# A change to a kernel

A Trainium2 kernel in raw Bass. Each change is traced through the code before it is run; then its result is given, and at the end why.

## The inputs

From the reference program:

~~~python
kernel_name = 'mk_sandwich_d1_jaxref_r4_07a4d1'
_drawn_inputs = setup_inputs
def setup_inputs(seed: int=0):
    np.random.seed(seed)
    _w = jnp.asarray
    def _L0_attn_setup():
        import jax, jax.numpy as jnp
        import numpy as np
        from jax import lax
        BLOCK_LEN = 128
        NEG_INF = -1000000000.0
        key = jax.random.key(seed)
        ks = jax.random.split(key, 8)
        N, L, Dm = (2, 2048, 1024)
        W, H, dh = (256, 16, 64)
        s = lambda fan: 1.0 / np.sqrt(fan)
        return {'inputs': jax.random.normal(ks[0], (N, L, Dm), jnp.float32), 'conv_w': jax.random.normal(ks[1], (3, Dm, 3 * W), jnp.float32) * s(3 * Dm), 'conv_b': jnp.zeros((3 * W,), jnp.float32), 'wq': jax.random.normal(ks[2], (W, H, dh), jnp.float32) * s(W), 'bq': jnp.zeros((H, dh), jnp.float32), 'wk': jax.random.normal(ks[3], (W, H, dh), jnp.float32) * s(W), 'bk': jnp.zeros((H, dh), jnp.float32), 'wv': jax.random.normal(ks[4], (W, H, dh), jnp.float32) * s(W), 'bv': jnp.zeros((H, dh), jnp.float32), 'wo': jax.random.normal(ks[5], (H, dh, W), jnp.float32) * s(H * dh), 'bo': jnp.zeros((W,), jnp.float32), 'proj_w': jax.random.normal(ks[6], (W, Dm), jnp.float32) * s(W), 'proj_b': jnp.zeros((Dm,), jnp.float32)}
    _L0_attn_in = _L0_attn_setup()
    def _L0_ffn_setup():
        import jax, jax.numpy as jnp
        import numpy as np
        LORA_R = 16
        SCALE = 16.0 / np.sqrt(16.0)
        NUM_EXPERTS = 4
        TOP_K = 2
        IN_F = 1024
        OUT_F = 1024
        key = jax.random.key(seed)
        k_x, k_a, k_b, k_r = jax.random.split(key, 4)
        x = jax.random.normal(k_x, (2, 512, IN_F), dtype=jnp.float32)
        A = jax.random.normal(k_a, (NUM_EXPERTS, LORA_R, IN_F), dtype=jnp.float32) * (1.0 / np.sqrt(IN_F))
        B = jax.random.normal(k_b, (NUM_EXPERTS, OUT_F, LORA_R), dtype=jnp.float32) * 0.02
        Wr = jax.random.normal(k_r, (NUM_EXPERTS, IN_F), dtype=jnp.float32) * 0.02
        return {'x': x, 'A': A, 'B': B, 'Wr': Wr}
    _L0_ffn_in = _L0_ffn_setup()
    _d = {'L0_attn_inputs': _L0_attn_in['inputs'], 'L0_attn_conv_w': _L0_attn_in['conv_w'], 'L0_attn_conv_b': _L0_attn_in['conv_b'], 'L0_attn_wq': _L0_attn_in['wq'], 'L0_attn_bq': _L0_attn_in['bq'], 'L0_attn_wk': _L0_attn_in['wk'], 'L0_attn_bk': _L0_attn_in['bk'], 'L0_attn_wv': _L0_attn_in['wv'], 'L0_attn_bv': _L0_attn_in['bv'], 'L0_attn_wo': _L0_attn_in['wo'], 'L0_attn_bo': _L0_attn_in['bo'], 'L0_attn_proj_w': _L0_attn_in['proj_w'], 'L0_attn_proj_b': _L0_attn_in['proj_b'], 'L0_ffn_A': _L0_ffn_in['A'], 'L0_ffn_B': _L0_ffn_in['B'], 'L0_ffn_Wr': _L0_ffn_in['Wr']}
    _x0 = _d['L0_attn_inputs']
    _d['L0_attn_inputs'] = jax.random.normal(jax.random.fold_in(jax.random.key(seed), 1), (4, 512, 1024), dtype=_x0.dtype)
    del _x0
    return _d
def setup_inputs(seed=0):
    import zlib
    import numpy as np
    out = dict(_drawn_inputs(seed))
    spreads = {'L0_attn_conv_b': (0.0, 0.1),
     'L0_attn_bq': (0.0, 0.1),
     'L0_attn_bk': (0.0, 0.1),
     'L0_attn_bv': (0.0, 0.1),
     'L0_attn_bo': (0.0, 0.1),
     'L0_attn_proj_b': (0.0, 0.1)}
    factors = {}
    for name, (base, spread) in spreads.items():
        noise = np.random.default_rng([zlib.crc32(name.encode()), seed]).standard_normal(out[name].shape)
        drawn = base * np.exp(spread * noise) if base else spread * noise
        out[name] = jnp.asarray(drawn.astype(out[name].dtype))
    for name, factor in factors.items():
        out[name] = (out[name] * factor).astype(out[name].dtype)
    return out
~~~

## The kernel

This version passes the check below. Parts that the changes do not touch are left out, as marked.

~~~python
import concourse.bass as bass
from concourse import mybir
from contextlib import ExitStack
F32 = mybir.dt.float32
I32 = mybir.dt.int32
F32R = mybir.dt.float32r
ALU = mybir.AluOpType
ACT = mybir.ActivationFunctionType
AX = mybir.AxisListType
P = 128
NB, L, D = 4, 512, 1024
TB = L // P
KD = D // P
# ... lines 14 to 23 left out
E, R = 4, 16
ER = E * R
# ... lines 26 to 34 left out
HALVES = KD // HALF
SLOTS = FILT * HALVES
ALL = NC * SLOTS
RAW_SLOTS, SPLIT_SLOTS = 4, 7
SUM_LEAD = 1
SUMS = 3
LOW_ON_DVE_FIRST = {1, 2, 5, 8, 11, 12, 15, 19, 20, 21, 23, 25, 29, 35, 36, 37, 40, 42, 46, 47}
LEAD, SLOW_LEAD, KEEP_LEAD = 5, 3, 2
# ... lines 43 to 60 stand in the diff
TURNS = {3: (0, 1), 4: (2, 3), 5: (4, 5), 6: (6,), 7: (7,)}
def slot_order(b, turn):
# ... lines 63 to 67 left out
def side(b):
    if b < 0:
        return {28 + 2 * t: [("load_x", (1, t))] for t in range(TB)}
    plan = {}
# ... lines 72 to 99 left out
CHUNKS = chunk_names()
# ... lines 101 to 111 left out
LOADED = [k for k, name in enumerate(CHUNKS) if not is_summed(name) and not is_whole(k)]
# ... lines 113 to 118 left out
def low_on_dve(k):
# ... lines 120 to 122 left out
    _, b, c, j, half = name
    turn = C_ORDER.index(c)
    return turn * SLOTS + slot_order(b, turn).index((j, half)) in LOW_ON_DVE_FIRST
class Plan:
    def __init__(self):
# ... lines 128 to 130 left out
        self.bank, self.drain = {}, {}
# ... lines 132 to 134 left out
    def put(self, *stage):
        self.stages.append(stage)
        self.known.add(stage)
    def at(self, name):
        return [s[1:] for s in self.stages if s[0] == name]
    def later(self, ticks, step):
        self.pending.append((self.clock + ticks, step))
    def tick(self):
        self.clock += 1
        due = [p for p in self.pending if p[0] <= self.clock]
        self.pending = [p for p in self.pending if p[0] > self.clock]
        for _, step in due:
            step()
# ... lines 148 to 150 left out
    def take(self, use, kind, *freed):
        turns = self.turns[kind]
        n = len(turns)
        turns.append(freed)
        self.bank[use] = kind, n % 2, turns[n - 2] if n >= 2 else None
    def drained(self, use, kind):
        self.drain[use] = self.turns[kind][-2:]
    def load_chunks(self):
# ... lines 159 to 161 left out
        while self.loaded < len(LOADED):
# ... lines 163 to 166 left out
            if n >= RAW_SLOTS and CHUNKS[LOADED[n - RAW_SLOTS]][:2] == ("conv", 0):
                _, _, c, _, half = CHUNKS[LOADED[n - RAW_SLOTS]]
# ... lines 169 to 212 left out
    def conv(self, b, turn, slot):
        c = C_ORDER[turn]
        if slot == 0 and turn == 1:
            self.drained(("conv", b), "stream")
# ... lines 217 to 224 left out
        for kt in range(KW):
# ... lines 226 to 242 left out
    def project_wo(self, b, h):
        if h == 0:
            self.drained(("project_wo", b), "side")
        self.use_chunk("wo", b, h)
        self.put("project_wo", b, h)
    def project_out(self, b, kinds=("side",) * TB):
        for t, kind in enumerate(kinds):
            for n in range(2):
# ... lines 251 to 253 left out
                self.put("project_out", b, t, n)
                self.put("proj_bias", b, t, n)
    def norm2(self, b, t0, n):
        self.std("ln2", b, t0, n)
    def norm3(self, b, t0, n):
        self.std("ln3", b, t0, n)
    def lora_turn(self, b, t):
        for half in range(2):
# ... lines 262 to 270 stand in the diff
    def lora_out(self, b, t0, n, kinds=("side", "turn")):
        for t, kind in zip(range(t0, t0 + n), kinds):
            for j in range(2):
                self.take(("lora_out", b, t, j), kind, "ln4", b, t, j)
        self.put("lora_out", b, t0, n)
        self.std("ln4", b, t0, n)
    def conv_chunks(self, b, a, z):
        plan = side(b - 1)
# ... lines 279 to 283 left out
    def step(self, stage, *args):
        steps = {
            "project_out": self.project_out, "norm2": self.norm2, "norm3": self.norm3, "lora_turn": self.lora_turn,
            "lora_mid": self.lora_mid, "turn_mid": self.turn_mid, "lora_out": self.lora_out,
        }
        if stage in steps:
            steps[stage](*args)
        else:
            self.put(stage, *args)
    def make(self):
        put = self.put
# ... lines 295 to 305 left out
        for kt in range(KD):
# ... lines 307 to 315 left out
            elif kt == 0:
                self.split_chunks(1)
        put("x_hi", 0, KD - 1)
        put("x_lo", 0, KD - 1)
# ... lines 320 to 325 stand in the diff
            done = 0
# ... lines 327 to 341 stand in the diff
                    self.project_wo(b, i - LAG)
                turns, before = TURNS.get(i, ()) if more else (), TURNS.get(i - 1, ()) if more else ()
# ... lines 344 to 386 left out
                if i == 0 and b and more:
                    for t in (TB - 2, TB - 1):
                        put("load_x", b + 1, t)
                if more and i in FILL:
                    self.conv_chunks(b + 1, done, done + FILL[i])
                    done += FILL[i]
            put("finish_wo", b)
# ... lines 394 to 403 stand in the diff
        self.sem, self.count, self.raised = sem, {e: i + 1 for i, e in enumerate(events)}, 0
    def __call__(self, *event):
        return self.sem, self.count[event]
    def __contains__(self, event):
        return event in self.count
    def now(self, *event):
        self.raised += 1
        assert self.count[event] == self.raised, event
        return self.sem, 1
# ... lines 413 to 422 left out
        self.engine, self.seen = engine, {}
    def wait_ge(self, sem, value):
        if self.seen.get(sem.name, 0) < value:
            self.engine.wait_ge(sem, value)
            self.seen[sem.name] = value
def build(nc, x, conv_w, wq, wk, wv, wo, proj_w, biases, proj_b, aw, b_t, out):
    with ExitStack() as ctx:
        def sb(name, shape, dt=F32):
            return ctx.enter_context(nc.sbuf_tensor(name, shape, dt))
        def sem(name):
            return ctx.enter_context(nc.semaphore(name))
        ident = sb("ident", [P, P])
# ... lines 435 to 440 left out
        aw_sb = sb("aw_sb", [P, KD, ER + E])
# ... lines 442 to 461 left out
        o_lo = sb("o_lo", [P, L], F32R)
        po_hi = sb("po_hi", [P, KW, L], F32R)
        po_lo = sb("po_lo", [P, KW, L], F32R)
        work = [sb(f"work{t}", [P, D]) for t in range(TB)]
        y = [v[:, t, :] for t in range(TB)]
        x3_t = prob_t[:, :, :].rearrange("p g (k n) -> p (g k) n", n=P)
# ... lines 468 to 473 left out
        norms = {}
        for name in ("ln1", "ln2", "ln3", "ln4"):
            norms[name] = (sb(name + "_mv", [P, TB, 2]), sb(name + "_r", [P, TB]), sb(name + "_nmr", [P, TB]))
# ... lines 477 to 483 stand in the diff
        rank = sb("rank", [P, TB, E])
        gtop = sb("gtop", [P, TB])
# ... lines 486 to 492 stand in the diff
        conv_banks = [bank[2:4], bank[0:2]]
        banks_of = {"stream": bank[0:2], "v": bank[2:4], "turn": bank[4:6], "side": bank[6:8]}
        kept_pairs = nc.dram_tensor("kept_pairs", (len(KEPT), P, 2, CHUNK), F32, kind="Internal").ap()
        plan = Plan()
        stages, at = plan.stages, plan.at
# ... lines 498 to 512 left out
        tiles = lambda name: [(b, t) for b, t0, n in at(name) for t in range(t0, t0 + n)]
# ... lines 514 to 516 left out
        chunk_used = Signal(sem("chunk_used"), plan.over)
# ... lines 518 to 522 left out
        proj_part = Signal(sem("proj_part"), [s for s in at("project_out") if s[1] < TB - 1])
        x3_turned = Signal(sem("x3_turned"), tiles_by_half("lora_turn"))
# ... lines 525 to 530 stand in the diff
        split_high = Signal(sem("split_high"), at("split"))
        m12_out = Signal(sem("m12_out"), at("conv_out"))
        c_high = Signal(sem("c_high"), at("conv_split"))
        v_out = Signal(sem("v_out"), at("project_v"))
        q_out = Signal(sem("q_out"), [(b, h) for b, h, j in at("project_qk") if j == 0])
# ... lines 536 to 542 stand in the diff
        moe_done = Signal(sem("moe_done"), tiles("out_shift"))
        lora_high = Signal(sem("lora_high"), [(i,) for i in range(2)])
        stats_done = Signal(sem("stats_done"), [
            e for s in stages for e in {
                "x_stats": lambda b, t: [("ln1", b, t)],
                "proj_bias": lambda b, t, n: [("ln2", b, t, n)],
                "x1_stats": lambda b, t0, n: [("ln3", b, t) for t in range(t0, t0 + n)],
                "lora_out": lambda b, t0, n: [("ln4", b, t, j) for t in range(t0, t0 + n) for j in range(2)],
            }.get(s[0], lambda *a: [])(*s[1:])])
        std_steps = Signal(sem("std_steps"), [s + (i,) for s in at("std") for i in range(3 + 3 * NEWTON_STEPS + (s[0] == "ln4"))])
# ... lines 553 to 566 left out
        rtotal_done = Signal(sem("rtotal_done"), at("normalise"))
        prob_t_full = Signal(sem("prob_t_full"), heads("turn_prob"))
# ... lines 569 to 574 stand in the diff
        shifted = Signal(sem("shifted"), at("gates"))
        mid2_full = Signal(sem("mid2_full"), at("gates"))
        ln4_added = Signal(sem("ln4_added"), [(b, t, j) for b, t in tiles("out_scale") for j in range(2)])
# ... lines 578 to 583 stand in the diff
        split_low_pool = Signal(sem("split_low_pool"), [(k,) for (k,) in at("split") if not low_on_dve(k)])
        m12_summed = Signal(sem("m12_summed"), [s + (i,) for s in at("conv_out") for i in range(2)])
# ... lines 586 to 589 left out
        s_tap1 = [[sem(f"s_tap1_{i}_{h}") for h in range(HALVES)] for i in range(2)]
        s_small, s_lora = sem("s_small"), sem("s_lora")
# ... lines 592 to 595 left out
        for stage, *a in stages:
# ... lines 597 to 606 left out
            elif stage == "load_x":
                work_full.expect(s_work[a[1]], "x", *a)
            elif stage == "load_residual":
                work_full.expect(s_work[a[1]], "residual", *a)
            elif stage == "store":
                for t in (a[1], a[1] + 1):
                    stored.expect(s_out[t], a[0], t)
        x_scaled = lambda b, t: x_scaled_act(b, t) if t < TB // 2 else x_scaled_dve(b, t)
# ... lines 615 to 620 stand in the diff
        proj_done = lambda b, t, n: proj_part(b, t, n) if t < TB - 1 else chunk_used(NUMBER["proj", b, n, KW - 1])
        c_turn = lambda c: C_ORDER.index(c)
        norm_done = lambda norm, b, t: next(std_done(*s[:3]) for s in at("std") if s[:2] == (norm, b) and s[2] <= t < s[2] + s[3])
        mid_ready = lambda b, t: next(mid_t_full(*s) for s in at("turn_mid") if s[0] == b and s[1] <= t < s[1] + s[2])
# ... lines 625 to 631 stand in the diff
            def take(use):
                kind, i, freed = plan.bank[use]
                if freed:
                    w.wait_ge(*bank_free(*freed))
                return banks_of[kind][i]
            def drained(use):
                for freed in plan.drain[use]:
# ... lines 639 to 651 left out
            def turn_x(b, kt):
                w.wait_ge(*ident_steps("full"))
                dst = take(("turn_x", b, kt))
# ... lines 655 to 658 left out
            def set_up():
                w.wait_ge(s_small, 3 * 16)
            def conv(b, turn, slot):
# ... lines 662 to 671 left out
                acc = (outer_bank[:, 0:L2], inner_bank[:, 0:L2], m2_bank[:, L2:L], m3_bank[:, L2:L])[j]
# ... lines 673 to 680 left out
            def project_v(b, n, t):
                if n == 0 and t == 0:
                    w.wait_ge(*conv_added(b, NC - 2))
                acc = take(("project_v", b, n, t))
# ... lines 685 to 694 left out
            def project_qk(b, h, j):
# ... lines 696 to 698 left out
                acc = take(("project_qk", b, h, j))
# ... lines 700 to 721 left out
            def turn_prob(b, h):
                for g in range(2):
                    dst = take(("turn_prob", b, h, g))
# ... lines 725 to 728 left out
            def attend(b, h):
                acc = take(("attend", b, h))
# ... lines 731 to 747 left out
            def project_out(b, t, n):
                acc = take(("project_out", b, t, n))
                toks = slice(t * P, (t + 1) * P)
                for kt in range(KW):
                    k, wh, wl = use_chunk("proj", b, n, kt)
                    w.wait_ge(*po_low_done(b, kt))
                    ins = mm3(acc[:, :], po_hi[:, kt, toks], po_lo[:, kt, toks], wh[:, :], wl[:, :], kt == 0, kt == KW - 1)
                    if t == TB - 1:
                        ins.then_inc(*chunk_used.now(k))
# ... lines 757 to 775 stand in the diff
                for i in range(n):
                    ins = pe.transpose(dst[:, i * P:(i + 1) * P], mid2[:, t0 + i, :].bitcast(F32), ident[:, :])
                ins.then_inc(*mid_turned.now(b, t0, n))
            def lora_out(b, t0, n):
                w.wait_ge(*mid_ready(b, t0))
                w.wait_ge(*lora_low(1))
                for t in range(t0, t0 + n):
                    for j in range(2):
                        acc = take(("lora_out", b, t, j))
                        cols = slice(j * 512, (j + 1) * 512)
                        pe.matmul(acc[:, :], mid_t[:, t, :], lora_b[0][:, cols], start=True, stop=False)
                        pe.matmul(acc[:, :], mid_t[:, t, :], lora_b[1][:, cols], start=False, stop=True).then_inc(*delta.now(b, t, j))
# ... lines 788 to 794 stand in the diff
                    run[stage](*args)
        def scalar_program(act):
            w = Waits(act)
            def scale_row(norm, b, t, dst, src):
                _, rr, nmr = norms[norm]
                w.wait_ge(*norm_done(norm, b, t))
                return act.activation(dst, src, ACT.Identity, bias=nmr[:, t:t + 1], scale=rr[:, t:t + 1])
            def scale_x(b, t):
                if t < TB // 2:
                    scale_row("ln1", b, t, work[t][:, :], work[t][:, :]).then_inc(*x_scaled_act.now(b, t))
            def small_on_act():
                w.wait_ge(s_small, 3 * 16)
            def copy_x(b, kt):
                w.wait_ge(*x_turned(b, kt))
                if b or kt >= 2:
                    w.wait_ge(*filt_pool(*back(KD, b, kt, 2)))
                    w.wait_ge(*filt_dve(*back(KD, b, kt, 2)))
                dst = banks_of["turn"][plan.bank["turn_x", b, kt][1]]
                act.activation(xt[kt % 2][:, 1:L + 1], dst[:, :], ACT.Copy).then_inc(*xt_full.now(b, kt))
# ... lines 814 to 846 left out
            def conv_split(b, turn):
# ... lines 848 to 850 left out
                elif b:
                    w.wait_ge(*v_full(b - 1, 1, TB - 1))
                w.wait_ge(*conv_added(b, turn))
                act.activation(c_hi[:, c, :], conv_out, ACT.Copy).then_inc(*c_high.now(b, turn))
            def project_v(b, n, t):
# ... lines 856 to 862 stand in the diff
                    kind, i, _ = plan.bank["project_qk", b, h, j]
                    w.wait_ge(*qk_done(b, h, 0))
                    if h:
                        w.wait_ge(*scored(b, h - 1, 1))
                    act.activation(q_t[:, :], banks_of[kind][i][:, :], ACT.Identity, bias=head_bias(0, h)).then_inc(*q_out.now(b, h))
# ... lines 868 to 874 left out
            def attend(b, h):
                kind, i, _ = plan.bank["attend", b, h]
# ... lines 877 to 879 left out
                act.activation(o_hi[:, :], banks_of[kind][i][:, :], ACT.Identity, bias=head_bias(2, h)).then_inc(*o_high.now(b, h))
            def finish_wo(b):
# ... lines 882 to 890 stand in the diff
                    w.wait_ge(*x3_turned(b, t, half))
                    if t:
                        w.wait_ge(*mid_done(b, t - 1))
                    act.activation(x3_t[:, half * 4:(half + 1) * 4, :], banks_of[kind][i][:, :].rearrange("p (k n) -> p k n", n=P),
                                   ACT.Copy).then_inc(*x3_t_full.now(b, t, half))
            def gates(b, t0, n):
# ... lines 897 to 899 left out
            def turn_mid(b, t0, n):
                kind, i, _ = plan.bank["turn_mid", b, t0]
                w.wait_ge(*mid_turned(b, t0, n))
                act.activation(mid_t[:, t0:t0 + n, :], banks_of[kind][i][:, 0:n * P].rearrange("p (t n) -> p t n", n=P),
                               ACT.Copy).then_inc(*mid_t_full.now(b, t0, n))
            def out_shift(b, t0, n):
                _, _, nmr = norms["ln4"]
                for t in range(t0, t0 + n):
                    w.wait_ge(*ln4_added(b, t, 1))
                    act.activation(work[t][:, :], work[t][:, :], ACT.Identity, bias=nmr[:, t:t + 1]).then_inc(*moe_done.now(b, t))
            def store(b, t0, n):
                for t in range(t0, t0 + n):
                    w.wait_ge(*moe_done(b, t))
                    act.dma_start(out[b * TB + t], work[t][:, :]).then_inc(s_out[t], 16)
# ... lines 914 to 917 left out
                act.dma_start(kept_pairs[KEPT_AT[weights_of(CHUNKS[k])], :, :, 0:n], w_pair[i][:, :, 0:n].bitcast(F32)).then_inc(s_kept[i], 16)
            run = {
# ... lines 920 to 926 stand in the diff
                    run[stage](*args)
        def vector_program(dve):
            w = Waits(dve)
            def std(norm, b, t0, n):
                mv, rr, nmr = norms[norm]
                ts = slice(t0, t0 + n)
                r, h, u = rr[:, ts], varh[:, ts], newton[:, ts]
                step = [0]
# ... lines 935 to 961 left out
            def x_stats(b, t):
                w.wait_ge(*work_full("x", b, t))
                both_halves(t, work[t]).then_inc(*stats_done.now("ln1", b, t))
            def scale_x(b, t):
                if t >= TB // 2:
                    _, rr, nmr = norms["ln1"]
                    w.wait_ge(*norm_done("ln1", b, t))
                    dve.tensor_scalar(work[t][:, :], work[t][:, :], rr[:, t:t + 1], nmr[:, t:t + 1],
                                      ALU.mult, ALU.add).then_inc(*x_scaled_dve.now(b, t))
            def filter_x(b, kt):
# ... lines 972 to 975 left out
                if b and (b > 1 or kt):
                    w.wait_ge(*f_low(*back(KD, b, kt, 1)))
                elif b or kt >= 2:
                    w.wait_ge(*f_low(*back(KD, b, kt, 2)))
# ... lines 980 to 985 left out
            def sum_(k):
                _, b, c, j, half = CHUNKS[k]
                cols = slice(half * CHUNK, (half + 1) * CHUNK)
                src = raw_of(k)
                if j == 3:
# ... lines 991 to 996 left out
                    dve.tensor_tensor(outer[:, cols], raw_of(first)[:, :], src[:, :], ALU.add).then_inc(*outer_full.now(c, half))
                elif j in (1, 2):
# ... lines 999 to 1004 left out
                    dve.tensor_tensor(src, outer[:, cols], tap1[c_turn(c) % 2][:, cols],
                                      ALU.add if j == 1 else ALU.subtract).then_inc(*sum_full.now(k))
# ... lines 1007 to 1017 left out
            def set_up():
                w.wait_ge(s_small, 3 * 16)
                w.wait_ge(*mask_steps("full"))
                w.wait_ge(*before_steps(E - 1))
            def conv_add(b, turn):
# ... lines 1023 to 1028 left out
                w.wait_ge(s_small, 3 * 16)
                w.wait_ge(*m12_summed(b, turn, 0))
                dve.scalar_tensor_tensor(out=conv_out[:, 0:L:2], in0=outer_bank[:, 0:L2], scalar=conv_bias(c),
                                         in1=m12_sums[:, 0, :], op0=ALU.add, op1=ALU.add).then_inc(*even_out.now(b, turn))
                w.wait_ge(*m12_summed(b, turn, 1))
                dve.scalar_tensor_tensor(out=conv_out[:, 1:L:2], in0=m12_sums[:, 1, :], scalar=conv_bias(c),
                                         in1=m3_bank[:, L2:L], op0=ALU.add, op1=ALU.subtract).then_inc(*conv_added.now(b, turn))
# ... lines 1036 to 1039 left out
            def project_qk(b, h, j):
                if j:
                    kind, i, _ = plan.bank["project_qk", b, h, j]
# ... lines 1043 to 1045 left out
                    dve.tensor_scalar(k_t[:, :], banks_of[kind][i][:, :], head_bias(1, h), None, ALU.add).then_inc(*k_out.now(b, h))
            def scores(b, h):
                for g in range(2):
# ... lines 1049 to 1056 left out
                    dve.tensor_scalar(ntop[:, g, :], top[:, g, :], -QK_SCALE, None, ALU.mult).then_inc(*ntop_done.now(b, h, g))
# ... lines 1058 to 1060 left out
            def turn_prob(b, h):
                for g in range(2):
                    kind, i, _ = plan.bank["turn_prob", b, h, g]
# ... lines 1064 to 1066 left out
                    dve.tensor_copy(prob_t[:, g, :], banks_of[kind][i][:, :]).then_inc(*prob_t_full.now(b, h, g))
            def attend(b, h):
                kind, i, _ = plan.bank["attend", b, h]
                w.wait_ge(*o_high(b, h))
                dve.scalar_tensor_tensor(out=o_lo[:, :], in0=banks_of[kind][i][:, :], scalar=head_bias(2, h), in1=o_hi[:, :].bitcast(F32),
                                         op0=ALU.add, op1=ALU.subtract).then_inc(*o_low_done.now(b, h))
            def finish_wo(b):
                for m in range(KW):
                    w.wait_ge(*po_high(b, m))
                    dve.scalar_tensor_tensor(out=po_lo[:, m, :], in0=wo_banks[m][:, :], scalar=out_bias(m), in1=po_hi[:, m, :].bitcast(F32),
                                             op0=ALU.add, op1=ALU.subtract).then_inc(*po_low_done.now(b, m))
            def proj_bias(b, t, n):
                kind, i, _ = plan.bank["project_out", b, t, n]
# ... lines 1080 to 1082 left out
                dve.tensor_tensor(half, banks_of[kind][i][:, :], projb[:, n * 512:(n + 1) * 512], ALU.add).then_inc(*attn_out.now(b, t, n))
                w.wait_ge(*attn_out(b, t, n))
                dve.bn_stats(stats[:, t, n, :], half).then_inc(*stats_done.now("ln2", b, t, n))
            def add_norm2(b, t0, n):
                _, rr, _ = norms["ln2"]
                w.wait_ge(*norm_done("ln2", b, t0))
                for t in range(t0, t0 + n):
                    w.wait_ge(*work_full("residual", b, t))
                    dve.scalar_tensor_tensor(out=work[t][:, :], in0=y[t], scalar=rr[:, t:t + 1], in1=work[t][:, :],
                                             op0=ALU.mult, op1=ALU.add).then_inc(*x1_done.now(b, t))
            def x1_stats(b, t0, n):
# ... lines 1094 to 1107 stand in the diff
                own = logits[:, ts, :].rearrange("p t (i o) -> p t i o", o=1).broadcast_to(wide)
                other = logits[:, ts, :].rearrange("p t (o j) -> p t o j", o=1).broadcast_to(wide)
                spread = lambda a, m: a[:, ts].rearrange("p (t o) -> p t o", o=1).broadcast_to([P, n, m])
                step = [0]
                def link(ins):
                    event = (b, t0, n, step[0])
                    ins.then_inc(*gate_steps.now(*event))
                    w.wait_ge(*gate_steps(*event))
                    step[0] += 1
                for t in range(t0, t0 + n):
                    w.wait_ge(*logits_out(b, t))
                link(dve.tensor_reduce(gtop[:, ts], logits[:, ts, :], AX.X, ALU.max))
                dve.tensor_tensor(gexp[:, ts, :], logits[:, ts, :], spread(gtop, E), ALU.subtract).then_inc(*shifted.now(b, t0, n))
# ... lines 1121 to 1138 left out
            def lora_out(b, t0, n):
                for t in range(t0, t0 + n):
                    for j in range(2):
                        kind, i, _ = plan.bank["lora_out", b, t, j]
                        w.wait_ge(*delta(b, t, j))
                        dve.bn_stats(stats[:, t, j, :], banks_of[kind][i][:, :]).then_inc(*stats_done.now("ln4", b, t, j))
            def out_scale(b, t0, n):
                _, rr, _ = norms["ln4"]
                w.wait_ge(*norm_done("ln4", b, t0))
                for t in range(t0, t0 + n):
                    for j in range(2):
                        kind, i, _ = plan.bank["lora_out", b, t, j]
                        half = work[t][:, j * 512:(j + 1) * 512]
                        dve.scalar_tensor_tensor(out=half, in0=banks_of[kind][i][:, :], scalar=rr[:, t:t + 1], in1=half,
                                                 op0=ALU.mult, op1=ALU.add).then_inc(*ln4_added.now(b, t, j))
            run = {
                "std": std, "x_stats": x_stats, "scale_x": scale_x, "filter_x": filter_x, "x_lo": x_lo, "sum": sum_, "split": split,
# ... lines 1156 to 1162 stand in the diff
                    run[stage](*args)
        def gpsimd_program(pool):
            w = Waits(pool)
            def constants():
                pool.memset(ident[:, :], 0.0).then_inc(*ident_steps.now("zero"))
                pool.memset(mask[:, :], 0.0).then_inc(*mask_steps.now("zero"))
                w.wait_ge(*ident_steps("zero"))
                pool.affine_select(out=ident[:, :], in_=ident[:, :], compare_op=ALU.not_equal, fill=1.0,
                                   base=0, pattern=[[-1, P]], channel_multiplier=1).then_inc(*ident_steps.now("full"))
# ... lines 1172 to 1177 stand in the diff
                pool.memset(before[:, :, :, :], 0.0).then_inc(*before_steps.now(0))
                w.wait_ge(*before_steps(0))
                for i in range(1, E):
                    pool.memset(before[:, :, i, 0:i], 1.0).then_inc(*before_steps.now(i))
            def filter_x(b, kt):
# ... lines 1183 to 1186 left out
                if b and (b > 1 or kt):
                    w.wait_ge(*f_low(*back(KD, b, kt, 1)))
                elif b or kt >= 2:
                    w.wait_ge(*f_low(*back(KD, b, kt, 2)))
                pool.tensor_tensor(buf[:, 0, :], d[0], d[2], ALU.subtract)
                pool.tensor_tensor(buf[:, 1, :], d[1], d[2], ALU.add).then_inc(*filt_pool.now(b, kt))
# ... lines 1193 to 1204 left out
            def normalise(b, h, g):
                w.wait_ge(*rtotal_done(b, h, g))
                pool.tensor_tensor(prob[:, g, :, :], prob[:, g, :, :],
                                   rtotal[:, g, :].rearrange("p (t o) -> p t o", o=1).broadcast_to([P, TB, P]),
                                   ALU.mult).then_inc(*prob_full.now(b, h, g))
# ... lines 1210 to 1215 left out
        def sync_program(sp):
# ... lines 1217 to 1229 left out
            def load(k):
# ... lines 1231 to 1233 left out
                if n >= RAW_SLOTS:
# ... lines 1235 to 1237 left out
                    if CHUNKS[earlier][:2] == ("conv", 0):
                        _, _, c, j, half = CHUNKS[earlier]
                        w.wait_ge(*outer_full(c, half))
                by_tile = slot[:, :].rearrange("p (k n) -> p k n", k=HALF)
                if name[0] == "conv":
                    _, b, c, j, half = name
# ... lines 1244 to 1247 left out
                elif name[0] == "v":
                    _, b, half, kt = name
                    sp.dma_start(slot[:, :], wv[kt * P:(kt + 1) * P, half * 512:(half + 1) * 512]).then_inc(full, 16)
                elif name[0] == "proj":
                    _, b, half, kt = name
# ... lines 1253 to 1265 left out
            def load_x(b, t):
# ... lines 1267 to 1325 left out
~~~

## The check

Each version is built for the chip and then run in the instruction-level simulator with its race detector on. The run must end, and the outputs must be finite and agree with the reference within bounds. A version can fail by a data race, a semaphore race, a deadlock, NaN or inf, wrong values, a read of memory that it has not written, or a refusal by the build. The simulator fills memory that was never written with NaN and refuses most reads of bytes that still belong to an earlier tile.

## Change 1, to the kernel above

~~~diff
--- before.py
+++ after.py
@@ -43,18 +43,19 @@
 LAG = 3
 SIDE = [
     (9, "project_out", ("side", "turn") * 2), (10, "norm2", 0, TB), (12, "add_norm2", 0, 1), (13, "add_norm2", 1, 1),
-    (14, "add_norm2", 2, 1), (15, "add_norm2", 3, 1), (16, "x1_stats", 0, 1), (17, "x1_stats", 1, 1), (18, "x1_stats", 2, 1),
-    (19, "x1_stats", 3, 1), (20, "norm3", 0, TB), (23, "scale3", 0, 2), (24, "scale3", 2, 2),
-    (26, "lora_turn", 0), (28, "lora_mid", 0), (28, "lora_turn", 1), (30, "lora_mid", 1), (30, "lora_turn", 2),
-    (32, "lora_mid", 2), (32, "lora_turn", 3), (34, "lora_mid", 3), (35, "gates", 0, TB), (38, "turn_mid", 0, TB),
-    (39, "lora_out", 0, 2), (43, "out_scale", 0, 2), (44, "lora_out", 2, 2), (44, "out_shift", 0, 2), (45, "store", 0, 2),
+    (14, "add_norm2", 2, 1), (15, "add_norm2", 3, 1), (16, "x1_stats", 0, 1), (16, "lora_turn", 0), (17, "x1_stats", 1, 1),
+    (18, "x1_stats", 2, 1), (18, "lora_mid", 0), (18, "lora_turn", 1), (19, "x1_stats", 3, 1), (20, "norm3", 0, TB),
+    (20, "lora_mid", 1), (20, "lora_turn", 2), (22, "mid_out", 0), (22, "mid_out", 1), (22, "lora_mid", 2), (22, "lora_turn", 3),
+    (24, "lora_mid", 3), (25, "mid_out", 2), (25, "mid_out", 3), (26, "gates", 0, TB), (29, "turn_mid", 0, TB),
+    (30, "lora_out", 0, 2), (34, "out_scale", 0, 2), (35, "lora_out", 2, 2), (35, "out_shift", 0, 2), (36, "store", 0, 2),
+    (39, "out_scale", 2, 2), (40, "out_shift", 2, 2), (41, "store", 2, 2),
 ]
 TAIL = [
-    ("project_out", ("side", "side", "stream", "stream")), ("norm2", 0, 2), ("add_norm2", 0, 2), ("x1_stats", 0, 2), ("norm3", 0, 2),
-    ("norm2", 2, 2), ("scale3", 0, 2), ("add_norm2", 2, 2), ("lora_turn", 0), ("lora_mid", 0), ("tick",), ("x1_stats", 2, 2),
-    ("norm3", 2, 2), ("lora_turn", 1), ("lora_mid", 1), ("tick",), ("scale3", 2, 2), ("gates", 0, 2), ("lora_turn", 2),
-    ("lora_mid", 2), ("tick",), ("lora_turn", 3), ("lora_mid", 3), ("tick",), ("turn_mid", 0, 2), ("gates", 2, 2),
-    ("lora_out", 0, 2, ("side", "v")), ("turn_mid", 2, 2), ("lora_out", 2, 2, ("stream", "turn")),
+    ("project_out", ("side", "side", "stream", "stream")), ("norm2", 0, TB), ("add_norm2", 0, 1), ("lora_turn", 0),
+    ("add_norm2", 1, 1), ("lora_mid", 0), ("lora_turn", 1), ("x1_stats", 0, 1), ("add_norm2", 2, 1), ("lora_mid", 1), ("lora_turn", 2),
+    ("x1_stats", 1, 1), ("add_norm2", 3, 1), ("lora_mid", 2), ("lora_turn", 3), ("x1_stats", 2, 1), ("x1_stats", 3, 1),
+    ("lora_mid", 3), ("norm3", 0, TB), ("mid_out", 0), ("mid_out", 1), ("mid_out", 2), ("mid_out", 3), ("gates", 0, TB),
+    ("turn_mid", 0, TB), ("lora_out", 0, TB, ("v", "stream", "side", "turn")),
     ("out_scale", 0, 2), ("out_shift", 0, 2), ("store", 0, 2), ("out_scale", 2, 2), ("out_shift", 2, 2), ("store", 2, 2),
 ]
 FILL = {HP: 2, HP + 1: 3, HP + 2: 3}
@@ -262,9 +263,9 @@
             self.take(("lora_turn", b, t, half), "turn", "x3_t", b, t, half)
         self.put("lora_turn", b, t)
     def lora_mid(self, b, t):
-        self.take(("lora_mid", b, t), "side", "logits", b, t)
+        if t % 2 == 0:
+            self.take(("lora_mid", b, t), "side", "logits", b, t + 1)
         self.put("lora_mid", b, t)
-        self.later(1, lambda: self.put("mid_out", b, t))
     def turn_mid(self, b, t0, n):
         self.take(("turn_mid", b, t0), "turn", "mid_t", b, t0, n)
         self.put("turn_mid", b, t0, n)
@@ -320,6 +321,8 @@
         done = HALF - 1
         put("lora_weights")
         put("set_up")
+        self.take(("aw_sum",), "turn", "aw_sum")
+        put("aw_sum")
         for b in range(NB):
             more = b + 1 < NB
             self.conv_chunks(b, done, ALL)
@@ -327,15 +330,9 @@
             for t in range(TB):
                 self.tick()
                 self.project_v(b, 0, t)
-                if b and t == 0:
-                    put("out_scale", b - 1, 2, 2)
-                    if more:
-                        put("load_x", b + 1, 0)
-                        put("load_x", b + 1, 1)
-                elif b and t == 1:
-                    put("out_shift", b - 1, 2, 2)
-                elif b and t == 2:
-                    put("store", b - 1, 2, 2)
+                if b and t == 0 and more:
+                    put("load_x", b + 1, 0)
+                    put("load_x", b + 1, 1)
             self.settle()
             for i in range(HP + LAG):
                 if i >= LAG:
@@ -394,10 +391,7 @@
             for t in range(TB):
                 put("load_residual", b, t)
         for stage, *args in TAIL:
-            if stage == "tick":
-                self.tick()
-            else:
-                self.step(stage, NB - 1, *args)
+            self.step(stage, NB - 1, *args)
         self.settle()
 class Signal:
     def __init__(self, sem, events):
@@ -477,7 +471,6 @@
         stats = sb("stats", [P, TB, 2, nc.vector.BN_STATS_DIM])
         varh = sb("varh", [P, TB])
         newton = sb("newton", [P, TB])
-        logits = sb("logits", [P, TB, E])
         above = sb("above", [P, TB, E, E])
         tied = sb("tied", [P, TB, E, E])
         before = sb("before", [P, TB, E, E])
@@ -486,7 +479,10 @@
         gexp = sb("gexp", [P, TB, E])
         gate = sb("gate", [P, TB, E])
         gsum = sb("gsum", [P, TB])
-        mid = sb("mid", [P, TB, ER])
+        lora_in = sb("lora_in", [P, TB, ER + E])
+        mid, logits = lora_in[:, :, 0:ER], lora_in[:, :, ER:ER + E]
+        aw_sum = sb("aw_sum", [P, ER + E])
+        aw_shift = sb("aw_shift", [P, TB, ER + E])
         mid2, mid_t = (tile[:, :].rearrange("p (t n) -> p t n", t=TB) for tile in (o_lo, o_hi))
         bank = [ctx.enter_context(nc.psum_tensor(f"bank{i}", [P, 512], F32)) for i in range(8)]
         score_banks, wo_banks = bank[2:4], bank[6:8]
@@ -525,6 +521,7 @@
         mid_done = Signal(sem("mid_done"), at("lora_mid"))
         mid_turned = Signal(sem("mid_turned"), at("turn_mid"))
         delta = Signal(sem("delta"), [(b, t, j) for b, t in tiles("lora_out") for j in range(2)])
+        aw_sum_done = Signal(sem("aw_sum_done"), at("aw_sum"))
         x_scaled_act = Signal(sem("x_scaled_act"), [s for s in at("scale_x") if s[1] < TB // 2])
         xt_full = Signal(sem("xt_full"), at("copy_x"))
         f_high = Signal(sem("f_high"), at("x_hi"))
@@ -536,7 +533,6 @@
         exp_done = Signal(sem("exp_done"), [s[:3] for s in at("exp") if s[3] == 1])
         o_high = Signal(sem("o_high"), at("attend"))
         po_high = Signal(sem("po_high"), [(b, m) for (b,) in at("finish_wo") for m in range(KW)])
-        ln3_done = Signal(sem("ln3_done"), tiles("scale3"))
         x3_t_full = Signal(sem("x3_t_full"), tiles_by_half("lora_turn"))
         gexp_done = Signal(sem("gexp_done"), at("gates"))
         mid_t_full = Signal(sem("mid_t_full"), at("turn_mid"))
@@ -569,6 +565,8 @@
         o_low_done = Signal(sem("o_low_done"), at("attend"))
         po_low_done = Signal(sem("po_low_done"), [(b, m) for (b,) in at("finish_wo") for m in range(KW)])
         attn_out = Signal(sem("attn_out"), at("proj_bias"))
+        aw_summed = Signal(sem("aw_summed"), at("aw_sum"))
+        shift_ready = Signal(sem("shift_ready"), at("mid_out"))
         x1_done = Signal(sem("x1_done"), tiles("add_norm2"))
         logits_out = Signal(sem("logits_out"), at("mid_out"))
         gate_steps = Signal(sem("gate_steps"), [s + (i,) for s in at("gates") for i in range(11)])
@@ -578,6 +576,7 @@
         lora_low = Signal(sem("lora_low"), [(i,) for i in range(2)])
         ident_steps = Signal(sem("ident_steps"), [("zero",), ("full",)])
         mask_steps = Signal(sem("mask_steps"), [("zero",), ("full",)])
+        ones_done = Signal(sem("ones_done"), at("constants"))
         pad_done = Signal(sem("pad_done"), [(i, col) for i in range(2) for col in (0, L + 1)])
         before_steps = Signal(sem("before_steps"), [(i,) for i in range(E)])
         filt_pool = Signal(sem("filt_pool"), at("filter_x"))
@@ -615,6 +614,8 @@
         split_low = lambda k: split_low_dve(k) if low_on_dve(k) else split_low_pool(k)
         raw_ready = lambda k: sum_full(k) if k in SUMMED else raw_full(k)
         conv_done = lambda b, turn: chunk_used(NUMBER["conv", b, C_ORDER[turn], J_ORDER[-1], HALVES - 1])
+        mid_place = lambda b, t: (*plan.bank["lora_mid", b, t - t % 2][:2], t % 2 * 256)
+        ones = o_lo[:, 0:P].bitcast(F32)
         v_full = lambda b, n, t: v_part(b, n, t) if t < TB - 1 else chunk_used(NUMBER["v", b, n, KW - 1])
         qk_done = lambda b, h, j: chunk_used(NUMBER["qk", b, h]) if j else q_part(b, h)
         wo_done = lambda b, h: chunk_used(NUMBER["wo", b, h])
@@ -625,7 +626,7 @@
         def bank_free(kind, *event):
             return {
                 "xt": xt_full, "v_out": v_out, "q_out": q_out, "k_out": k_out, "prob_t": prob_t_full, "o_low": o_low_done,
-                "attn_out": attn_out, "x3_t": x3_t_full, "logits": logits_out, "mid_t": mid_t_full, "ln4": ln4_added,
+                "attn_out": attn_out, "x3_t": x3_t_full, "logits": logits_out, "mid_t": mid_t_full, "ln4": ln4_added, "aw_sum": aw_summed,
             }[kind](*event)
         def tensor_program(pe):
             w = Waits(pe)
@@ -757,19 +758,29 @@
                 if t < TB - 1:
                     ins.then_inc(*proj_part.now(b, t, n))
             def lora_turn(b, t):
-                w.wait_ge(*ln3_done(b, t))
+                w.wait_ge(*x1_done(b, t))
                 for half in range(2):
                     dst = take(("lora_turn", b, t, half))
                     for i in range(4):
                         kt = half * 4 + i
-                        ins = pe.transpose(dst[:, i * P:(i + 1) * P], y[t][:, kt * P:(kt + 1) * P], ident[:, :])
+                        ins = pe.transpose(dst[:, i * P:(i + 1) * P], work[t][:, kt * P:(kt + 1) * P], ident[:, :])
                     ins.then_inc(*x3_turned.now(b, t, half))
             def lora_mid(b, t):
-                acc = take(("lora_mid", b, t))
+                if t % 2 == 0:
+                    take(("lora_mid", b, t))
+                kind, i, col = mid_place(b, t)
+                acc = banks_of[kind][i][:, col:col + ER + E]
                 for kt in range(KD):
                     w.wait_ge(*x3_t_full(b, t, kt // 4))
-                    ins = pe.matmul(acc[:, 0:ER + E], x3_t[:, kt, :], aw_sb[:, kt, :], start=kt == 0, stop=kt == KD - 1)
+                    ins = pe.matmul(acc, x3_t[:, kt, :], aw_sb[:, kt, :], start=kt == 0, stop=kt == KD - 1)
                 ins.then_inc(*mid_done.now(b, t))
+            def sum_aw():
+                acc = take(("aw_sum",))
+                w.wait_ge(s_small, 3 * 16)
+                w.wait_ge(*ones_done())
+                for kt in range(KD):
+                    ins = pe.matmul(acc[:, 0:ER + E], ones, aw_sb[:, kt, :], start=kt == 0, stop=kt == KD - 1)
+                ins.then_inc(*aw_sum_done.now())
             def turn_mid(b, t0, n):
                 dst = take(("turn_mid", b, t0))
                 w.wait_ge(*mid2_full(b, t0, n))
@@ -788,7 +799,7 @@
             run = {
                 "turn_x": turn_x, "set_up": set_up, "conv": conv, "project_v": project_v, "project_qk": project_qk, "scores": scores,
                 "turn_prob": turn_prob, "attend": attend, "project_wo": project_wo, "project_out": project_out,
-                "lora_turn": lora_turn, "lora_mid": lora_mid, "turn_mid": turn_mid, "lora_out": lora_out,
+                "lora_turn": lora_turn, "lora_mid": lora_mid, "turn_mid": turn_mid, "lora_out": lora_out, "aw_sum": sum_aw,
             }
             for stage, *args in stages:
                 if stage in run:
@@ -856,7 +867,7 @@
                 kind, i, _ = plan.bank["project_v", b, n, t]
                 w.wait_ge(*v_full(b, n, t))
                 if b:
-                    w.wait_ge(*x3_turned(b - 1, t, 1))
+                    w.wait_ge(*x1_done(b - 1, t))
                 act.activation(v[:, t, n * 512:(n + 1) * 512], banks_of[kind][i][:, :], ACT.Copy).then_inc(*v_out.now(b, n, t))
             def project_qk(b, h, j):
                 if j == 0:
@@ -882,9 +893,6 @@
                 for m in range(KW):
                     w.wait_ge(*wo_done(b, HP - 1))
                     act.activation(po_hi[:, m, :], wo_banks[m][:, :], ACT.Identity, bias=out_bias(m)).then_inc(*po_high.now(b, m))
-            def scale3(b, t0, n):
-                for t in range(t0, t0 + n):
-                    scale_row("ln3", b, t, y[t], work[t][:, :]).then_inc(*ln3_done.now(b, t))
             def lora_turn(b, t):
                 for half in range(2):
                     kind, i, _ = plan.bank["lora_turn", b, t, half]
@@ -920,7 +928,7 @@
                 "scale_x": scale_x, "small_on_act": small_on_act, "copy_x": copy_x, "x_hi": x_hi, "split": split,
                 "lora_weights": lora_weights, "conv_out": conv_out_, "conv_split": conv_split, "project_v": project_v,
                 "project_qk": project_qk, "exp": exp, "attend": attend, "finish_wo": finish_wo, "keep": keep, "store": store,
-                "scale3": scale3, "lora_turn": lora_turn, "gates": gates, "turn_mid": turn_mid, "out_shift": out_shift,
+                "lora_turn": lora_turn, "gates": gates, "turn_mid": turn_mid, "out_shift": out_shift,
             }
             for stage, *args in stages:
                 if stage in run:
@@ -1094,14 +1102,22 @@
                 for t in range(t0, t0 + n):
                     w.wait_ge(*x1_done(b, t))
                     both_halves(t, work[t]).then_inc(*stats_done.now("ln3", b, t))
+            def sum_aw():
+                kind, i, _ = plan.bank["aw_sum",]
+                w.wait_ge(*aw_sum_done())
+                dve.tensor_copy(aw_sum[:, :], banks_of[kind][i][:, 0:ER + E]).then_inc(*aw_summed.now())
             def mid_out(b, t):
-                kind, n, _ = plan.bank["lora_mid", b, t]
-                acc = banks_of[kind][n]
-                w.wait_ge(*mid_done(b, t))
+                kind, i, col = mid_place(b, t)
+                _, rr, nmr = norms["ln3"]
+                w.wait_ge(*norm_done("ln3", b, t))
+                w.wait_ge(*aw_summed())
                 if b:
                     w.wait_ge(*mid2_full(b - 1, 0, TB))
-                dve.tensor_copy(mid[:, t, :], acc[:, 0:ER])
-                dve.tensor_copy(logits[:, t, :], acc[:, ER:ER + E]).then_inc(*logits_out.now(b, t))
+                dve.tensor_scalar(aw_shift[:, t, :], aw_sum[:, :], nmr[:, t:t + 1], None, ALU.mult).then_inc(*shift_ready.now(b, t))
+                w.wait_ge(*mid_done(b, t - t % 2 + 1))
+                w.wait_ge(*shift_ready(b, t))
+                dve.scalar_tensor_tensor(out=lora_in[:, t, :], in0=banks_of[kind][i][:, col:col + ER + E], scalar=rr[:, t:t + 1],
+                                         in1=aw_shift[:, t, :], op0=ALU.mult, op1=ALU.add).then_inc(*logits_out.now(b, t))
             def gates(b, t0, n):
                 ts = slice(t0, t0 + n)
                 wide = [P, n, E, E]
@@ -1156,7 +1172,7 @@
                 "lora_weights": lora_weights, "set_up": set_up, "conv_add": conv_add, "conv_split": conv_split,
                 "project_qk": project_qk, "scores": scores, "normalise": normalise, "turn_prob": turn_prob, "attend": attend,
                 "finish_wo": finish_wo, "proj_bias": proj_bias, "add_norm2": add_norm2, "x1_stats": x1_stats, "mid_out": mid_out,
-                "gates": gates, "lora_out": lora_out, "out_scale": out_scale,
+                "gates": gates, "lora_out": lora_out, "out_scale": out_scale, "aw_sum": sum_aw,
             }
             for stage, *args in stages:
                 if stage in run:
@@ -1172,6 +1188,7 @@
                 w.wait_ge(*mask_steps("zero"))
                 pool.affine_select(out=mask[:, :], in_=mask[:, :], compare_op=ALU.is_ge, fill=NEG_INF,
                                    base=0, pattern=[[-1, P]], channel_multiplier=1).then_inc(*mask_steps.now("full"))
+                pool.memset(ones, 1.0).then_inc(*ones_done.now())
                 for i in range(2):
                     for col in (0, L + 1):
                         pool.memset(xt[i][:, col:col + 1], 0.0).then_inc(*pad_done.now(i, col))
~~~

### Trace

**1. The diff in order.**
- `SIDE`/`TAIL`: `scale3` goes, `lora_turn`/`lora_mid` move before norm3, `mid_out` becomes explicit, and the last `out_scale`/`out_shift`/`store` move into conv slots 39–41. The tail's `lora_out` covers four tiles with kinds v, stream, side, turn.
- `Plan.lora_mid`: one side bank per tile pair; the deferred `mid_out` goes.
- `make`: one extra "turn" take and an `aw_sum` stage; the stores after `project_v` go.
- Buffers: `logits` and `mid` become views of `lora_in` [P,4,68]; `aw_sum` and `aw_shift` are new.
- Signals: `ln3_done` goes; `aw_sum_done`, `aw_summed`, `shift_ready`, `ones_done` come.
- `mid_place` gives columns 0 or 256; `ones` is a view of `o_lo`; `bank_free` gains a key.
- PE: `lora_turn` reads `work`; `lora_mid` writes half banks; `sum_aw` is new.
- ACT: the wait of `project_v` becomes `x1_done`; `scale3` goes.
- DVE: `sum_aw`, and `mid_out` applies the norm. Pool: memset of `ones`.

**2. Algebra.** Before, y = rr·x1 + nmr was multiplied by A. Now `lora_in` = (x1·A)·rr + nmr·colsum(A). `sum_aw` uses a stationary [128,128] of ones and moving `aw_sb[:, kt, :]` [128,68], over kt 0..7 with start at 0 and stop at 7. Every output partition holds the sum over all 1024 rows. `scalar_tensor_tensor` multiplies by `rr` and adds `aw_shift`, which is the same expression. Operands are F32, so only fp32 rounding differs. A routing flip would need a near tie of that size; none is visible.

**3. Who writes `ones` and `aw_sb` first?** Pool: `pool.memset(ones, 1.0).then_inc(*ones_done.now())`; PE waits `ones_done()`. `at("constants")` yields one empty tuple, so `now()` and the call agree at 1, given a stage of that name (its put is left out). For `aw_sb`, PE waits `s_small` at 48; the earlier `lora_mid` had no other load wait on PE, so that count covers `aw_sb`. Next writer of `o_lo`: DVE `attend`, after DVE itself waited `aw_sum_done()`, so the last PE read has finished. Closed.

**4. Does an F32 write into the F32R tensor `o_lo` offend the build?** `ones` is bitcast to F32 both for the memset and for the matmul, so that matmul is plain fp32. The later F32R reads of `o_lo` in `project_wo` follow a full-row F32R write by DVE. The Trainium skill does not say whether a builder check looks at every writer of the tensor. This stays a small open risk.

**5. The extra turn take.** `take(("aw_sum",), "turn", "aw_sum")` stores `freed = ("aw_sum",)`. It is preceded by `turn_x`, so the eight takes 0..7 make this n=8: bank index 0, freed by turn 6's `xt_full(0,6)`. The next takes shift parity, but readers look up `plan.bank[...]`. The second take after it waits `bank_free("aw_sum")`, that is `aw_summed()` = 1, raised by DVE `tensor_copy`. The copy's stage comes earlier. Closed.

**6. Two tiles in one PSUM bank.** Tile 0 goes to columns 0:68, tile 1 to 256:324, both inside 512. Does tile 1's start destroy tile 0? The Trainium skill's PSUM page says the first matmul clears bits over the whole bank, not data. Tile 0's group ended with stop at kt=7 before tile 1 begins, so nothing still accumulates. Does DVE read tile 0 while PE writes tile 1 in that bank, which that page calls a collision? `mid_out` waits `mid_done(b, t - t % 2 + 1)`: for t=0 that is tile 1, for t=2 tile 3. No overlap. The bank is released by `logits_out(b, t+1)`, whose count includes tile t. The next side taker, `lora_out(0)`, waits `logits_out(b,1)`. Closed.

**7. Order of the DVE chain in `mid_out`.** `norm_done("ln3", b, t)` is a wait on a std stage. At slot 20 `norm3` is put; `mid_out` comes at 22 and 25. In the tail `norm3` directly precedes `mid_out`; the old tail already put DVE `add_norm2` directly after `norm2`, so std enters the list at once. `tensor_scalar` writes `aw_shift` and raises `shift_ready`; the next instruction waits it, which closes the same-engine read-after-write named on the Vector page. `aw_sum` is covered by `w.wait_ge(*aw_summed())`. Operands: one PSUM input, one SBUF tensor and a [P,1] scalar, all legal.

**8. Reuse of `lora_in`, `aw_shift`, `nmr`.** For b≥1 `mid_out` waits `mid2_full(b - 1, 0, TB)`, an event of the single `gates(b-1,0,TB)`; that form holds for b=0..2, and the tail also uses (3,0,TB). `gates` waited all four `logits_out`, so the reads of `aw_shift` and the norm scalars are over before the next batch rewrites them. The strided view `logits` is only reduced, read by a subtract, sliced, split with size-one dims and broadcast on the printed lines. The uses of `mid` in `gates` are left out.

**9. `work` and `y`.** PE waits `x1_done(b,t)` and transposes `work[t]`, which holds x1. The next writer is `out_scale`, which waits ln4's std, hence `delta`, hence matmuls issued after those transposes. The Trainium skill's TensorE page has matmuls end in program order, so the reads are over. `y[t]` lies in `v`; its last printed reader is DVE `add_norm2`, and `project_v` waits `x1_done(b - 1, t)`. No PE reader of `y` remains, so the replaced wait is sufficient. Next, `x3_t` in `prob_t`: ACT waits `mid_done(b,t-1)` for t>0, and the attends of the batch precede slot 16 on PE.

**10. Cycle search.** Slots: `add_norm2` 12–15; lora_turn 0 at 16; mid 0, turn 1 at 18; mid 1, turn 2 at 20; `mid_out` 0,1, mid 2, turn 3 at 22; mid 3 at 24; `mid_out` 2,3 at 25; gates 26; `lora_out` 0–1 at 30; `out_scale` 34; `lora_out` 2–3 at 35; `out_scale` 39. ACT's `lora_turn(t)` waits `mid_done(t-1)`, listed before it each time. `lora_out(2,2)` needs the side and turn banks of tiles 0 and 1, freed at 34. In the tail, `add_norm2(t)` precedes `lora_turn(t)`, and `lora_mid(3)` precedes every `mid_out`. All printed waits point backwards in the stage list, so no cycle forms.

**11. Tail banks.** `lora_out(0, TB, ("v","stream","side","turn"))` takes eight different banks. v is bank 2:4, shared with scores; the old tail used it too, and PE arrives only after `mid_ready`, far behind the last exp. stream waits `attn_out` of tiles 2–3, side waits `logits_out`. In turn, j=0 waits `x3_t_full(3,1)` and j=1 waits `mid_t_full(3,0,4)`; both stages are earlier. Closed.

**12. Store and load.** `store` for tiles 2–3 now precedes `load_x(b+1, …)` of every tile; the `stored` counts follow stage order. The waits inside `load_x` are left out.

**13. Space and names.** SBUF growth is 1088+272+1088−64−1024 = 1360 bytes per partition; the total cannot be formed. Three more semaphores net. `ln3_done` has no printed user left.

**14. Weighing.** The riskiest access is the half-bank read beside the second tile's start; `w.wait_ge(*mid_done(b, t - t % 2 + 1))` closes it. What remains is the F32 memset into an F32R tensor and unprinted uses of `mid`. The forecast is a pass.

Verdict before the run: it passes the check (chance of passing: 79 in 100).

### Result

The version passed the check. It also gave the right result on a Trainium2 chip.

## Why change 1 passed

A near version failed with a data race:

~~~text
PsumBankConflict: PSUM bank conflict (core 0): DVE READ(bank6) and the earlier PE WRITE(bank6) both use PSUM bank 6, partitions 0-31, and nothing orders them: the earlier instruction is PE instruction #1364 and engine DVE is only synchronized with PE instructions through #1324.
Prior Instruction I-1742 :  PE Matmult out=[dt.float32@bank6_set+256:[[512, 128], [1, 68]]] in=[dt.float32@aw_sb_set+476:[[544, 128], [1, 68]], dt.float32@prob_t_set+896:[[1024, 128], [1, 128]]] start_tensor_calc=False stop_tensor_calc=True tile_size=(128, 128) tile_position=(0, 0)  update:S[mid_done]++1
[cut]
~~~

From that version to this one:

~~~diff
--- before.py
+++ after.py
@@ -56,5 +56,5 @@
     ("x1_stats", 1, 1), ("add_norm2", 3, 1), ("lora_mid", 2), ("lora_turn", 3), ("x1_stats", 2, 1), ("x1_stats", 3, 1),
     ("lora_mid", 3), ("norm3", 0, TB), ("mid_out", 0), ("mid_out", 1), ("mid_out", 2), ("mid_out", 3), ("gates", 0, TB),
-    ("turn_mid", 0, TB), ("lora_out", 0, 4, ("v", "v", "stream", "stream")),
+    ("turn_mid", 0, TB), ("lora_out", 0, TB, ("v", "stream", "side", "turn")),
     ("out_scale", 0, 2), ("out_shift", 0, 2), ("store", 0, 2), ("out_scale", 2, 2), ("out_shift", 2, 2), ("store", 2, 2),
 ]
@@ -1115,5 +1115,5 @@
                     w.wait_ge(*mid2_full(b - 1, 0, TB))
                 dve.tensor_scalar(aw_shift[:, t, :], aw_sum[:, :], nmr[:, t:t + 1], None, ALU.mult).then_inc(*shift_ready.now(b, t))
-                w.wait_ge(*mid_done(b, t))
+                w.wait_ge(*mid_done(b, t - t % 2 + 1))
                 w.wait_ge(*shift_ready(b, t))
                 dve.scalar_tensor_tensor(out=lora_in[:, t, :], in0=banks_of[kind][i][:, col:col + ER + E], scalar=rr[:, t:t + 1],
~~~

The easiest place to break it is the shared PSUM bank. `mid_place` puts an even tile at column 0 and the odd tile of its pair at column 256 of one bank, so DVE can read the even half while PE still writes the odd half. The columns are disjoint, but the PSUM page states that a TensorE write and a VectorE read collide by bank and quadrant, not by address.

`w.wait_ge(*mid_done(b, t - t % 2 + 1))` keeps it right. For tiles 0 and 1 it waits for tile 1, for tiles 2 and 3 for tile 3, so the pair's last matmul has completed before either half is read.

The near version had `w.wait_ge(*mid_done(b, t))`. Its message names a PE write to `bank6_set+256`, 68 columns, with `update:S[mid_done]++1`: the last matmul of an odd tile, PE #1364, while DVE is synchronized only through #1324. The DVE read of bank6 is not printed as an instruction; likely it is the `scalar_tensor_tensor` of the even tile. In the message's range, partitions 0-31, the two share a quadrant. The diff's other hunk does not touch this wait: with `("v", "v", ...)` tile 1's take would wait for tile 0's `ln4_added`, which `out_scale` raises only after the std over all four tiles, so that hunk mends a separate cycle.

The other direction is held by `"logits", b, t + 1`: the bank goes to its next taker only after the odd tile's `logits_out`, which also counts the even tile.

The trace in hindsight. The forecast was right. Step 6 decided it: it asked whether DVE reads tile 0 while PE writes tile 1 and closed that with the pair wait, the very line the near version lacks.

Step 1 is false for `SIDE` in saying that `lora_turn` and `lora_mid` move before norm3: there only `lora_turn` 0 and 1 and `lora_mid` 0 do, and the rest follow norm3 at slot 20 or later. Step 11 is imprecise in "stream waits `attn_out` of tiles 2–3": a take waits on the use two turns back, and the last two stream takes before `lora_out` are tile 3 with n 0 and 1, so the events waited for are tile 3's; their counts include tile 2's, and the step's conclusion stands.

The result settles step 4's doubt: the build accepts the F32 memset into `o_lo`. It also settles the unprinted uses of `mid` in `gates` and the waits inside `load_x`. Step 5 rested on left-out lines for the eight `turn_x` takes, step 7 for the body of `std`, and step 9 for what `half` names in `proj_bias`.

To carry over. When a change packs two matmul groups into one PSUM bank and quadrant at different columns, check that every VectorE read of either half waits for the last matmul of both groups, or that the group still to be written waits for that read, because the conflict goes by bank and quadrant, not by column.
